# A change to a kernel

A Trainium2 kernel in Tile for eight cores. Each change is traced through the code before it is run; then its result is given, and at the end why.

## The inputs

From the reference program:

~~~python
kernel_name = 'mk_flamingo_gated_d2_seqx_r8_54fc59'
~~~

The reference program's inputs, by name, type and shape, before any split over the cores:

~~~text
x: bfloat16 [8, 128, 256]
fside_S2_0: bfloat16 [128]
ctx_2048: bfloat16 [8, 128, 256]
mask_Bx1x2048_fk1: bfloat16 [8, 1, 256]
g_xattn: bfloat16 [2]
g_ffn: bfloat16 [2]
L0_xattn_k: bfloat16 [16, 256]
L0_ffn_kernel: bfloat16 [256, 256]
L0_ffn_bias: bfloat16 [256]
L1_xattn_Wq: bfloat16 [128, 128]
L1_xattn_bq: bfloat16 [128]
L1_xattn_Wk: bfloat16 [128, 128]
L1_xattn_bk: bfloat16 [128]
L1_xattn_Wv: bfloat16 [128, 128]
L1_xattn_bv: bfloat16 [128]
L1_ffn_gate_w: bfloat16 [8, 256]
L1_ffn_w_gate: bfloat16 [8, 256, 176]
L1_ffn_w_up: bfloat16 [8, 256, 176]
L1_ffn_w_down: bfloat16 [8, 176, 256]
L1_ffn_sw_gate: bfloat16 [256, 704]
L1_ffn_sw_up: bfloat16 [256, 704]
L1_ffn_sw_down: bfloat16 [704, 256]
L1_ffn_shared_gate_w: bfloat16 [256, 1]
~~~

## The kernel

This version passes the check below.

~~~python
import numpy as np
import ml_dtypes
import concourse.bass as bass
from concourse import mybir
BF = mybir.dt.bfloat16
F16 = mybir.dt.float16
F32 = mybir.dt.float32
I8 = mybir.dt.int8
ALU = mybir.AluOpType
ACT = mybir.ActivationFunctionType
AX = mybir.AxisListType
P = 128
D = 256
NH0, HD0 = 16, 8
NH1 = 16
NE, FI, FS = 8, 176, 704
OFF = 1536.0
EPS = 1e-5
def input_shard_spec():
    b = ("core_a", "core_b", "hbm")
    return {
        "x": (b, None, None),
        "ctx_2048": (b, None, None),
        "mask_Bx1x2048_fk1": (b, None, None),
    }
def _const_table():
    c = {}
    p = np.arange(P)
    c["exp"] = (p[:, None] % 32 == np.arange(256)[None, :] // 8).astype(float)
    c["tri"] = (p[:, None] + p[None, :] >= 127).astype(float)
    c["ex2"] = (p[:, None] % 16 == np.arange(P)[None, :] // 8).astype(float)
    c["m16"] = (p[:, None] // 16 == np.arange(8)[None, :]).astype(float)
    z = np.zeros((P, 240))
    for hh in range(2):
        for i in range(8):
            for j in range(8):
                z[hh * 64 + i * 8 + j, 112 + hh * 8 + j] = 1.0
    c["sel"] = z
    c["blk"] = (p[:, None] // 8 == p[None, :] // 8).astype(float)
    c["hm"] = ((p[:, None] // 8) % 4 == np.arange(4)[None, :]).astype(float)
    c["ones"] = np.ones((P, P))
    c["zero"] = np.zeros((P, P))
    off, o, cols = {}, 0, []
    for k, v in c.items():
        off[k] = (o, v.shape[1])
        o += v.shape[1]
        cols.append(v)
    return np.concatenate(cols, 1).astype(ml_dtypes.bfloat16), off
def kernel(tc, ins, outs):
    nc = tc.nc
    table, off = _const_table()
    cdram = nc.inline_tensor(table)
    with tc.sbuf_pool(name="work", bufs=1) as wp:
        def st(shape, dt, name, **kw):
            return wp.tile(shape, dt, name=name, **kw)
        every = st([P, 8, D], BF, "every")
        mine = st([P, D], BF, "mine")
        with tc.manual_schedule():
            _body(tc, nc, ins, st, off, cdram, mine)
        ov = outs[0][:, :, :].rearrange("r p f -> p r f")
        parts = [slice(n, n + 32) for n in range(0, P, 32)]
        with tc.collective(replica_groups=[list(range(8))], shared_outs=[every[:]], sems=len(parts)) as cc:
            for n, hf in enumerate(parts):
                cc.remote_dma_broadcast_einops(every[hf], mine[hf], remote_sem=cc.sems[n], repeat="R p f -> S p R f")
            for n, hf in enumerate(parts):
                cc.wait_inc(cc.sems[n], 16, acquire=[every[hf]])
        for hf in parts:
            nc.sync.dma_start(out=ov[hf], in_=every[hf])
def _body(tc, nc, ins, st, off, cdram, mine):
    V_, S_, G_, T_, SY = nc.vector, nc.scalar, nc.gpsimd, nc.tensor, nc.sync
    x_sb = st([P, D], BF, "x_sb")
    c_sb = st([P, D], BF, "c_sb")
    NC1 = off["sel"][0]
    cst = st([P, NC1], BF, "cst")
    cs2 = st([P, off["zero"][0] - NC1], BF, "cs2")
    T_sb = st([P, NH0, D], BF, "T_sb")
    skip = st([P, 1], BF, "skip")
    gts = st([P, 4], BF, "gts")
    kd = ins["L0_xattn_k"][:, :]
    kscr = nc.dram_tensor("kscr", [8, 384], BF)
    kern = st([P, 2, D], BF, "kern")
    b0 = st([P, D], BF, "b0")
    b0c = st([P, 2], BF, "b0c")
    wqkv = st([P, 3, P], BF, "wqkv")
    bqk = st([P, 2], BF, "bqk")
    bv = st([1, P], BF, "bv")
    ms16 = st([P, 2], BF, "ms16")
    mrow = st([1, D], BF, "mrow")
    gw = st([9, D], BF, "gw")
    wg = st([P, NE, 2, FI], BF, "wg")
    wu = st([P, NE, 2, FI], BF, "wu")
    sg = st([P, 2, FS], BF, "sg")
    su = st([P, 2, FS], BF, "su")
    wd = st([P, 11, D], BF, "wd")
    sd = st([P, 6, D], BF, "sd")
    gx, gf, bb, mk = ins["g_xattn"][:], ins["g_ffn"][:], ins["L0_ffn_bias"][:], ins["mask_Bx1x2048_fk1"][0, 0, :]
    def C(k):
        o, n = off[k]
        return cst[:, o : o + n] if o < NC1 else cs2[:, o - NC1 : o - NC1 + n]
    def load_T(h, src, base, step):
        SY.dma_start(out=T_sb[:, h : h + 4, :], in_=bass.AP(tensor=src.tensor, offset=base, ap=[[1, P], [step, 4], [1, D]]))
    SY.dma_start(out=x_sb[:], in_=ins["x"][0, :, :])
    S_.dma_start(out=c_sb[:], in_=ins["ctx_2048"][0, :, :])
    ks = kscr[:, :]
    SY.dma_start(out=b0[:], in_=bass.AP(tensor=bb.tensor, offset=0, ap=[[0, P], [1, D]]))
    load_T(4, kd, 4 * D - 127, D)
    SY.dma_start(out=cst[:], in_=cdram[:, 0:NC1])
    load_T(8, kd, 8 * D - 127, D)
    SY.dma_start(
        out=bass.AP(tensor=ks.tensor, offset=P, ap=[[4 * 384, 2], [384, 4], [1, D]]),
        in_=bass.AP(tensor=kd.tensor, offset=0, ap=[[12 * D, 2], [D, 4], [1, D]]))
    SY.dma_start(out=kscr[:, 0:P], in_=cdram[0:8, off["zero"][0] : off["zero"][0] + P])
    SY.dma_start(out=kern[:], in_=ins["L0_ffn_kernel"][:, :].rearrange("(c p) f -> p c f", p=P))
    SY.dma_start(out=cs2[:], in_=cdram[:, NC1 : off["zero"][0]])
    SY.dma_start(out=b0c[:], in_=bass.AP(tensor=bb.tensor, offset=0, ap=[[1, P], [P, 2]]))
    load_T(12, ks, 4 * 384 + 1, 384)
    load_T(0, ks, 1, 384)
    for n, k in enumerate(["L1_xattn_Wq", "L1_xattn_Wk", "L1_xattn_Wv"]):
        SY.dma_start(out=wqkv[:, n, :], in_=ins[k][:, :])
    SY.dma_start(out=bqk[:, 0:1], in_=ins["L1_xattn_bq"][:].rearrange("(p o) -> p o", o=1))
    SY.dma_start(out=bqk[:, 1:2], in_=ins["L1_xattn_bk"][:].rearrange("(p o) -> p o", o=1))
    SY.dma_start(out=ms16[:], in_=bass.AP(tensor=mk.tensor, offset=mk.offset, ap=[[1, P], [P, 2]]))
    SY.dma_start(out=bv[:], in_=ins["L1_xattn_bv"][:].rearrange("(o p) -> o p", o=1))
    SY.dma_start(out=gw[0:8, :], in_=ins["L1_ffn_gate_w"][:, :])
    SY.dma_start(out=gw[8:9, :], in_=ins["L1_ffn_shared_gate_w"][:, :].rearrange("d o -> o d"))
    SY.dma_start(out=mrow[:], in_=ins["mask_Bx1x2048_fk1"][0, :, :])
    for w, k in ((wg, "L1_ffn_w_gate"), (wu, "L1_ffn_w_up")):
        SY.dma_start(out=w[:].rearrange("p e c i -> p e (c i)"), in_=ins[k][:, :, :].rearrange("e (p c) i -> p e (c i)", c=2))
    SY.dma_start(out=sg[:], in_=ins["L1_ffn_sw_gate"][:, :].rearrange("(p c) i -> p c i", c=2))
    SY.dma_start(out=su[:], in_=ins["L1_ffn_sw_up"][:, :].rearrange("(p c) i -> p c i", c=2))
    SY.dma_start(out=sd[:, 0:5, :], in_=ins["L1_ffn_sw_down"][0 : 5 * P, :].rearrange("(c p) h -> p c h", p=P))
    SY.dma_start(out=sd[64:P, 5, :], in_=ins["L1_ffn_sw_down"][5 * P : FS, :])
    SY.dma_start(
        out=wd[:], in_=ins["L1_ffn_w_down"][:, :, :].rearrange("e i h -> (e i) h").rearrange("(c p) h -> p c h", p=P)
    )
    nhalf = st([P, 1], F32, "nhalf")
    V_.memset(nhalf[:], -0.5)
    warm = st([P, 1], F32, "warm")
    S_.preload_act_table_set("natural_log_exp_and_others")
    eps = st([P, 1], F32, "eps")
    V_.memset(eps[:], EPS)
    ident = st([P, P], BF, "ident")
    identf = st([P, P], F32, "identf")
    zz = st([P, 2 * D], BF, "zz")
    V_.memset(zz[:], 0.0)
    row = st([1, 3, P], F16, "row")
    V_.memset(row[:, 0, :], 1.0)
    V_.memset(row[:, 1:3, :], -OFF)
    G_.memset(ident[:], 1.0)
    G_.affine_select(
        out=ident[:], in_=ident[:], pattern=[[-1, P]], compare_op=ALU.is_equal, fill=0.0, base=0, channel_multiplier=1)
    G_.dma_start(out=skip[:], in_=ins["fside_S2_0"][:].rearrange("(p o) -> p o", o=1))
    G_.dma_start(out=gts[:, 0:2], in_=bass.AP(tensor=gx.tensor, offset=0, ap=[[0, P], [1, 2]]))
    G_.dma_start(out=gts[:, 2:4], in_=bass.AP(tensor=gf.tensor, offset=0, ap=[[0, P], [1, 2]]))
    V_.tensor_copy(out=identf[:], in_=ident[:])
    ident = ident[:]
    dcol = st([1, 8, 10], BF, "dcol")
    V_.memset(dcol[:], 0.0)
    V_.memset(dcol[:, :, 8:9], 1.0)
    magic = st([P, 1], F32, "magic")
    V_.memset(magic[:], 1.0)
    def chunks(ap):
        return ap.rearrange("p (c m) -> p c m", c=2)
    def pow_rstd(var, rs, scale, nm):
        ve = st([P, 1], F32, "ve" + nm)
        G_.tensor_scalar(out=ve[:], in0=var, scalar1=scale, scalar2=EPS, op0=ALU.mult, op1=ALU.add)
        G_.tensor_tensor(out=rs[:], in0=ve[:], in1=nhalf[:], op=ALU.pow)
    def act_rstd(ss, rs):
        S_.activation(out=rs[:], in_=ss[:], func=ACT.Ln, scale=1.0 / D, bias=eps[:])
        S_.activation(out=rs[:], in_=rs[:], func=ACT.Exp, scale=-0.5)
    ps_yc = tc.psum_pool(name="ps_y", bufs=2)
    ps_y = ps_yc.__enter__()
    with (
        tc.psum_pool(name="ps_t", bufs=1) as ps_t,
        tc.psum_pool(name="ps_w", bufs=2) as ps_w,
    ):
        spare = ps_t.tile([P, 2 * D], F32, name="spare", tag="d")
        def busy(n):
            for _ in range(n):
                T_.matmul(spare[:], zz[:, 0:P], zz[:], start=True, stop=True)
        busy(5)
        T_.matmul(spare[:, 0:D], zz[:, 0:P], zz[:, 0:D], start=True, stop=True)
        s6 = st([P, 6], F32, "s6")
        mv = st([P, 2], F32, "mv")
        V_.bn_stats(out=s6[:], in_=x_sb[:])
        V_.bn_aggr(out=mv[:], in_=s6[:])
        v = st([P, 2, P], F32, "v")
        V_.tensor_scalar(out=v[:], in0=chunks(x_sb[:])[:, :, ::-1], scalar1=mv[:, 0:1], scalar2=None, op0=ALU.subtract)
        am = st([P, 4], F32, "am")
        ami = st([P, 4], F32, "ami")
        V_.tensor_reduce(out=am[:, 2:3], in_=b0[:], axis=AX.X, op=ALU.max, apply_absolute_value=True)
        V_.tensor_scalar(out=am[:, 2:3], in0=am[:, 2:3], scalar1=1.0 / 127.0, scalar2=1e-35, op0=ALU.mult, op1=ALU.max)
        V_.reciprocal(out=ami[:, 2:3], in_=am[:, 2:3])
        r0 = st([P, 1], F32, "r0")
        sr = st([P, 1], F32, "sr")
        pow_rstd(mv[:, 1:2], r0, 1.0, "0")
        vc = st([P, 2, P], F32, "vc")
        vx = st([P, 2, P], F16, "vx")
        G_.tensor_tensor(out=vc[:], in0=v[:][:, :, ::-1], in1=chunks(c_sb[:]), op=ALU.mult)
        G_.tensor_tensor(out=sr[:], in0=skip[:], in1=r0[:], op=ALU.mult)
        G_.tensor_scalar(out=vx[:], in0=vc[:], scalar1=0.0, scalar2=sr[:], op0=ALU.add, op1=ALU.mult)
        gt = st([P, 4], F32, "gt")
        cT_ps = ps_t.tile([P, 2, P], BF, name="cT_ps", tag="a")
        cT = st([P, 2, P], BF, "cT")
        cr = st([P, 2, P], BF, "cr")
        for c in range(2):
            S_.copy(out=cr[:, c, :], in_=chunks(c_sb[:])[:, c, ::-1])
        for c in range(2):
            T_.transpose(cT_ps[:, c, :], cr[:, c, :], ident)
        S_.copy(out=cT[:], in_=cT_ps[:])
        vT_ps = ps_t.tile([P, 2, P], F32, name="vT_ps", tag="b")
        for c in range(2):
            T_.transpose(vT_ps[:, c, :], v[:, c, :], identf[:])
        vT2 = spare[:, 0:D].rearrange("p (c a d) -> p c a d", c=2, a=4)
        for c in range(2):
            T_.transpose(spare[:, c * P : (c + 1) * P], v[:, c, :], identf[:])
        T_.matmul(spare[:, D : 2 * D], zz[:, 0:P], zz[:, 0:D], start=True, stop=True)
        vTs = st([P, 2, 64], F32, "vTs")
        vTv = vTs[:].rearrange("p c (a d) -> p c a d", a=2)
        ex2 = st([P, P], F32, "ex2")
        rm = st([P, 8], F32, "rm")
        rx = st([P, 8], F32, "rx")
        S_.copy(out=ex2[:], in_=C("ex2"))
        S_.copy(out=vTv, in_=vT2[:, :, 0::3, :])
        x1r = st([P, 8, D], F32, "x1r")
        xps = {}
        def expand(t2):
            xps[t2] = xp = ps_w.tile([P, 2, D], F32, name="xp", tag="w")
            for n in range(2):
                eo = off["exp"][0] + n * P
                T_.matmul(xp[:, n, :], cst[16 * t2 : 16 * t2 + 32, eo : eo + P], c_sb[16 * t2 : 16 * t2 + 32, :], start=True, stop=True)
        def evac(t2):
            for n in range(2):
                S_.activation(out=x1r[:, t2 + n, :], in_=xps[t2][:, n, :], func=ACT.Copy, scale=rx[:, t2 + n : t2 + n + 1])
        expand(2)
        kv = st([P, 2, NH0, 8, 8], F16, "kv")
        def mkkv(eng, vT, h0, o, cc=(0, 1)):
            for c in cc:
                eng.tensor_tensor(
                    out=kv[:, c, h0 : h0 + 4, :, :],
                    in0=vT[:, c, o : o + 32].rearrange("p (h i) -> p h i", i=8).unsqueeze(3).to_broadcast([P, 4, 8, 8]),
                    in1=cT[:, c, h0 * 8 : h0 * 8 + 32].rearrange("p (h j) -> p h j", j=8).unsqueeze(2).to_broadcast([P, 4, 8, 8]),
                    op=ALU.mult)
        mkkv(V_, vT_ps, 4, 32, (0,))
        V_.tensor_scalar(out=rm[:], in0=C("m16"), scalar1=r0[:], scalar2=None, op0=ALU.mult)
        mkkv(V_, vT_ps, 4, 32, (1,))
        rx_ps = ps_t.tile([P, 8], F32, name="rx_ps", tag="a")
        T_.matmul(rx_ps[:], ex2[:], rm[:], start=True, stop=True)
        S_.copy(out=rx[:], in_=rx_ps[:])
        evac(2)
        S_.activation(out=gt[:], in_=gts[:], func=ACT.Exp, scale=2.0)
        Tt = st([P, 8, P], BF, "Tt")
        tri = C("tri").unsqueeze(1).to_broadcast([P, 4, P])
        V_.tensor_tensor(out=Tt[:, 0:4, :], in0=T_sb[:, 4:8, 0:P], in1=tri, op=ALU.mult)
        G_.tensor_tensor(out=Tt[:, 4:8, :], in0=T_sb[:, 8:12, 0:P], in1=tri, op=ALU.mult)
        mkkv(V_, vT_ps, 8, 64)
        mkkv(G_, vTs, 12, 32)
        mkkv(G_, vTs, 0, 0)
        yx = st([P, 8, D], F16, "yx")
        def conv(t, y_ps, n):
            for hh in range(2):
                h = 2 * t + hh
                o = y_ps[hh * 64 : hh * 64 + 64, n, :]
                l0 = kv[:, 0, h, :, :].rearrange("p i j -> p (i j)")
                l1 = kv[:, 1, h, :, :].rearrange("p i j -> p (i j)")
                if 4 <= h < 12:
                    tr = Tt[:, h - 4, :]
                    T_.matmul(o[:, 0:P], l0, tr, start=True, stop=False, skip_group_check=True)
                    T_.matmul(o[:, P:D], l0, T_sb[:, h, P:D], start=False, stop=False, skip_group_check=True)
                else:
                    tr = T_sb[:, h, 0:P]
                    T_.matmul(o, l0, T_sb[:, h, :], start=True, stop=False, skip_group_check=True)
                T_.matmul(o[:, P:D], l1, tr, start=False, stop=True, skip_group_check=True)
        def gate2(t, y_ps):
            V_.tensor_tensor(out=yx[:, t : t + 2, :], in0=y_ps[:], in1=x1r[:, t : t + 2, :], op=ALU.mult)
        def gate(t, y_ps, n):
            V_.tensor_tensor(out=yx[:, t, :], in0=y_ps[:, n, :], in1=x1r[:, t, :], op=ALU.mult)
        acc = ps_t.tile([P, D], F32, name="acc", tag="c")
        def gather(t, first=False, last=False):
            so = off["sel"][0] - NC1
            T_.matmul(acc[:], cs2[:, so + 112 - 16 * t : so + 240 - 16 * t], yx[:, t, :], start=first, stop=last)
        def y_tile():
            return ps_y.tile([P, 2, D], F32, name="y_ps")
        expand(4)
        evac(4)
        S_.activation(out=gt[:], in_=gt[:], func=ACT.Ln, bias=magic[:])
        ya = y_tile()
        conv(2, ya, 0)
        conv(3, ya, 1)
        S_ps = ps_t.tile([P, D], F32, name="S_ps", tag="b")
        T_.matmul(S_ps[:], C("blk"), vx[:].rearrange("p c m -> p (c m)"), start=True, stop=True)
        kT = ps_t.tile([P, 2, D], BF, name="kT", tag="a")
        for f in range(2):
            for c in range(2):
                T_.transpose(kT[:, f, c * P : (c + 1) * P], kern[:, c, f * P : (f + 1) * P], ident)
        yb = y_tile()
        conv(4, yb, 0)
        conv(5, yb, 1)
        expand(6)
        lnb = st([P, 1], F32, "lnb")
        S_.activation(out=lnb[:], in_=am[:, 2:3], func=ACT.Ln)
        evac(6)
        S_.activation(out=gt[:], in_=gt[:], func=ACT.Exp, scale=-1.0)
        z = st([P, D], F16, "z")
        gate(2, ya, 0)
        gate(3, ya, 1)
        V_.tensor_tensor(out=z[:], in0=S_ps[:], in1=c_sb[:], op=ALU.mult)
        gate2(4, yb)
        expand(0)
        evac(0)
        S_.activation(out=gt[:], in_=gt[:], func=ACT.Identity, scale=-2.0, bias=magic[:])
        gather(2, first=True)
        T_.matmul(acc[:], ident, z[:], start=False, stop=False)
        ya = y_tile()
        conv(6, ya, 0)
        conv(7, ya, 1)
        gather(3)
        V_.tensor_reduce(out=am[:, 0:2], in_=kT[:], axis=AX.X, op=ALU.max, apply_absolute_value=True)
        V_.tensor_scalar(out=am[:, 0:2], in0=am[:, 0:2], scalar1=1.0 / 127.0, scalar2=1e-35, op0=ALU.mult, op1=ALU.max)
        V_.reciprocal(out=ami[:, 0:2], in_=am[:, 0:2])
        gate2(6, ya)
        yb = y_tile()
        conv(0, yb, 0)
        conv(1, yb, 1)
        gather(4)
        gather(5)
        gather(6)
        gather(7)
        gate(0, yb, 0)
        gate(1, yb, 1)
        gather(0)
        gather(1, last=True)
        x1 = st([P, D], F32, "x1")
        sm1 = st([P, 1], F32, "sm1")
        nm1 = st([P, 1], F32, "nm1")
        xc = st([P, D + 1], F32, "xc")
        G_.memset(xc[:, D : D + 1], 1e-35)
        qt = st([P, 2, D], I8, "qt")
        for f in range(2):
            S_.activation(out=qt[:, f, :], in_=kT[:, f, :], func=ACT.Copy, scale=ami[:, f : f + 1])
        V_.scalar_tensor_tensor(out=x1[:], in0=acc[:], scalar=gt[:, 0:1], in1=x_sb[:], op0=ALU.mult, op1=ALU.add, accum_out=sm1[:])
        V_.tensor_scalar(out=nm1[:], in0=sm1[:], scalar1=-1.0 / D, scalar2=None, op0=ALU.mult)
        qb = st([P, 2], I8, "qb")
        qbi = st([P, 2], BF, "qbi")
        G_.tensor_scalar(out=qb[:], in0=b0c[:], scalar1=ami[:, 2:3], scalar2=-127.0, op0=ALU.mult, op1=ALU.max)
        G_.tensor_copy(out=qbi[:], in_=qb[:])
        kq = st([P, 2, D], F16, "kq")
        for f in range(2):
            G_.tensor_scalar(out=kq[:, f, :], in0=qt[:, f, :], scalar1=am[:, f : f + 1], scalar2=0.0, op0=ALU.mult, op1=ALU.add)
        wT_ps = ps_w.tile([P, 3, P], BF, name="wT_ps", tag="w")
        for n in range(3):
            T_.transpose(wT_ps[:, n, :], wqkv[:, n, :], ident)
        wT = st([P, 3, P], BF, "wT")
        S_.copy(out=wT[:], in_=wT_ps[:])
        kqp = ps_t.tile([P, 2, D], F32, name="kqp", tag="a")
        for f in range(2):
            for c in range(2):
                T_.matmul(kqp[:, c, f * P : (f + 1) * P], kq[:, f, c * P : (c + 1) * P], ident, start=True, stop=True)
        qT_ps = ps_t.tile([P, 2, P], F32, name="qT_ps", tag="b")
        T_.matmul(qT_ps[:], row[:, 0, :], row[:, 1:3, :], start=True, stop=False, skip_group_check=True)
        k_ps = ps_w.tile([P, D], F32, name="k_ps", tag="w")
        T_.matmul(k_ps[:], wT[:, 1, :], c_sb[:], start=True, stop=True)
        b0_ps = ps_w.tile([2, D], F32, name="b0_ps", tag="w")
        for c in range(2):
            T_.matmul(b0_ps[:, c * P : (c + 1) * P], qbi[:, c : c + 1].to_broadcast([P, 2]), ident, start=True, stop=True)
        busy(3)
        rs1 = st([P, 1], F32, "rs1")
        vs1 = st([P, 1], F32, "vs1")
        sq = st([P, D], F32, "sq")
        S_.activation(out=sq[:], in_=x1[:], func=ACT.Square, bias=nm1[:], accum_out=vs1[:])
        sd1 = st([P, 1], F32, "sd1")
        S_.activation(out=sd1[:], in_=vs1[:], func=ACT.Ln, scale=1.0 / D, bias=eps[:])
        sb1 = st([P, 1], F32, "sb1")
        S_.activation(out=sb1[:], in_=sd1[:], func=ACT.Exp, scale=0.5, bias=lnb[:])
        S_.activation(out=rs1[:], in_=sd1[:], func=ACT.Exp, scale=-0.5)
        xcc = st([P, D], F32, "xcc")
        V_.tensor_scalar(out=xc[:, 0:D], in0=x1[:], scalar1=nm1[:], scalar2=1.0 / 127.0, op0=ALU.add, op1=ALU.mult)
        G_.tensor_scalar(out=xcc[:], in0=x1[:], scalar1=nm1[:], scalar2=1.0, op0=ALU.add, op1=ALU.mult)
        a0 = st([P, 4], F32, "a0")
        V_.tensor_reduce(out=a0[:, 0:1], in_=xc[:], axis=AX.X, op=ALU.max, apply_absolute_value=True)
        V_.reciprocal(out=a0[:, 1:2], in_=a0[:, 0:1])
        hl = st([P, 2], BF, "hl")
        iv = st([P, 1], F32, "iv")
        G_.tensor_tensor(out=iv[:], in0=sb1[:], in1=a0[:, 1:2], op=ALU.mult)
        G_.tensor_copy(out=hl[:, 0:1], in_=iv[:])
        G_.tensor_tensor(out=hl[:, 1:2], in0=iv[:], in1=hl[:, 0:1], op=ALU.subtract)
        G_.tensor_scalar(out=a0[:, 2:3], in0=a0[:, 0:1], scalar1=rs1[:], scalar2=gt[:, 2:3], op0=ALU.mult, op1=ALU.mult)
        kqd = st([P, 2, D], F16, "kqd")
        S_.copy(out=kqd[:], in_=kqp[:])
        b0r = st([2, D], BF, "b0r")
        S_.copy(out=b0r[:], in_=b0_ps[:])
        q0 = st([P, D], F16, "q0")
        V_.tensor_scalar(out=q0[:], in0=xcc[:], scalar1=a0[:, 1:2], scalar2=OFF, op0=ALU.mult, op1=ALU.add)
        qT = st([P, 2, P], BF, "qT")
        for c in range(2):
            T_.matmul(qT_ps[:, c, :], q0[:, c * P : (c + 1) * P], ident, start=False, stop=True, skip_group_check=True)
        ivr = st([2, P], BF, "ivr")
        T_.matmul(spare[0:2, 0:P], hl[:], ident, start=True, stop=True)
        S_.copy(out=ivr[:], in_=spare[0:2, 0:P])
        V_.tensor_scalar(out=qT[:], in0=qT_ps[:], scalar1=127.0, scalar2=-127.0, op0=ALU.min, op1=ALU.max)
        qa = st([P, 4], F32, "qa")
        V_.tensor_reduce(out=qa[:, 2:3], in_=k_ps[:], axis=AX.X, op=ALU.max, apply_absolute_value=True)
        y2 = ps_t.tile([P, D], F32, name="y2", tag="c")
        for c in range(2):
            T_.matmul(y2[:], qT[:, c, :], kqd[:, c, :], start=(c == 0), stop=False)
        T_.matmul(y2[:], ivr[:], b0r[:], start=False, stop=True)
        yb16 = st([P, D], BF, "yb16")
        yq = st([P, D], I8, "yq")
        e0 = st([P, 3], F32, "e0")
        V_.tensor_scalar(out=yb16[:], in0=y2[:], scalar1=1.0 / 127.0, scalar2=1e-35, op0=ALU.mult, op1=ALU.max, accum_out=e0[:, 0:1])
        V_.reciprocal(out=e0[:, 1:2], in_=e0[:, 0:1])
        bqkf = st([P, 2], F32, "bqkf")
        hmf = st([P, 2, 4], F32, "hmf")
        ms = st([P, 2], F32, "ms")
        tmr = st([1, D], BF, "tmr")
        negm = st([1, D], BF, "negm")
        V = st([P, 2, NH1, 10], F16, "V")
        msg = st([P, 2], F32, "msg")
        G_.tensor_copy(out=ms[:], in_=ms16[:])
        G_.tensor_tensor(out=msg[:], in0=ms[:], in1=gt[:, 1:2].to_broadcast([P, 2]), op=ALU.mult)
        G_.tensor_copy(out=bqkf[:], in_=bqk[:])
        G_.tensor_copy(out=hmf[:, 0, :], in_=C("hm"))
        G_.tensor_scalar(out=hmf[:, 1, :], in0=hmf[:, 0, :], scalar1=bqkf[:, 1:2], scalar2=None, op0=ALU.mult)
        G_.tensor_tensor(out=e0[:, 2:3], in0=e0[:, 0:1], in1=a0[:, 2:3], op=ALU.mult)
        V_.tensor_scalar(out=yq[:], in0=y2[:], scalar1=e0[:, 1:2], scalar2=0.0, op0=ALU.mult, op1=ALU.max)
        x2 = st([P, D], F32, "x2")
        s62 = st([P, 6], F32, "s62")
        mv2 = st([P, 2], F32, "mv2")
        nm2 = mv2[:, 0:1]
        V_.scalar_tensor_tensor(out=x2[:], in0=yq[:], scalar=e0[:, 2:3], in1=x1[:], op0=ALU.mult, op1=ALU.add)
        V_.bn_stats(out=s62[:], in_=x2[:])
        V_.bn_aggr(out=mv2[:], in_=s62[:])
        ones = C("ones")
        v_ps = ps_w.tile([P, 2, P], F32, name="v_ps", tag="w")
        for c in range(2):
            T_.matmul(v_ps[:, c, :], c_sb[:, c * P : (c + 1) * P], wT[:, 2, :], start=True, stop=False)
            T_.matmul(v_ps[:, c, :], ones[0:1, :], bv[:], start=False, stop=True)
        km = st([P, 4, D], F16, "km")
        for j in range(4):
            S_.activation(out=km[:, j, :], in_=k_ps[:], func=ACT.Identity, scale=hmf[:, 0, j : j + 1], bias=hmf[:, 1, j : j + 1])
        for c in range(2):
            S_.activation(
                out=V[:, c, :, 0:8], in_=v_ps[:, c, :].rearrange("p (h d) -> p h d", d=8), func=ACT.Copy, scale=msg[:, c : c + 1])
            G_.tensor_copy(out=V[:, c, :, 8:9], in_=ms[:, c : c + 1].unsqueeze(2).to_broadcast([P, NH1, 1]))
        gT_ps = ps_t.tile([P, 2, 10], BF, name="gT_ps", tag="a")
        for c in range(2):
            T_.transpose(gT_ps[:, c, 0:9], gw[:, c::2], ident[0:9, 0:9])
        gwT = st([P, 2, 9], BF, "gwT")
        S_.copy(out=gwT[:], in_=gT_ps[:, :, 0:9])
        o_ps = [y_tile()[:].rearrange("p n f -> p (n f)") for g in range(2)]
        ov = [o[:, 0:160].rearrange("p (t h e) -> p t h e", t=2, h=8) for o in o_ps]
        nT_ps = o_ps[0][:, D : 2 * D].rearrange("p (c m) -> p c m", c=2)
        xo = o_ps[1][:, D : 2 * D].rearrange("p (m t) -> p t m", t=2)
        nT = st([P, 2, P], F16, "nT")
        on = st([P, 2, NH1, 8], F16, "on")
        den = st([P, 2, NH1], F32, "den")
        def init(banks=(0, 1)):
            for g in banks:
                T_.matmul(o_ps[g][:], zz[:, 0:P], zz[:], start=True, stop=False, skip_group_check=True)
                for t in range(2):
                    T_.matmul(
                        ov[g][:, t, :, :], tmr[:, t::2], dcol[:], start=False, stop=False, skip_group_check=True)
        n2 = st([P, D], F16, "n2")
        rs2 = st([P, 1], F32, "rs2")
        wqr = st([P, P], F16, "wqr")
        S_.activation(out=rs2[:], in_=mv2[:, 1:2], func=ACT.Ln, bias=eps[:])
        S_.activation(out=rs2[:], in_=rs2[:], func=ACT.Exp, scale=-0.5)
        V_.tensor_scalar(out=n2[:], in0=x2[:], scalar1=nm2, scalar2=None, op0=ALU.subtract)
        G_.tensor_scalar(out=tmr[:], in0=mrow[:], scalar1=-1e38, scalar2=1e38, op0=ALU.mult, op1=ALU.add)
        G_.tensor_scalar(out=tmr[:], in0=tmr[:], scalar1=1.0, scalar2=1e-30, op0=ALU.mult, op1=ALU.add)
        G_.tensor_scalar(out=negm[:], in0=mrow[:], scalar1=-1.0, scalar2=1e6 * np.sqrt(8.0), op0=ALU.add, op1=ALU.mult)
        xlo = st([P, D], F16, "xlo")
        G_.tensor_tensor(out=xlo[:], in0=x2[:], in1=n2[:], op=ALU.subtract)
        cen = st([P, 2 * P], F16, "cen")
        G_.memset(cen[:], -1.0 / D)
        G_.tensor_tensor(out=cen[:, P : 2 * P], in0=cen[:, P : 2 * P], in1=ident, op=ALU.add)
        init()
        def add_x2(w):
            T_.matmul(o_ps[1][:, D : 2 * D], ident, w[:], start=False, stop=False, skip_group_check=True)
        def nt_init():
            for c in range(2):
                T_.matmul(nT_ps[:, c, :], n2[:, c::2], ident, start=False, stop=False, skip_group_check=True)
        V_.tensor_scalar(out=wqr[:], in0=wT[:, 0, :], scalar1=rs2[:], scalar2=None, op0=ALU.mult)
        V_.tensor_scalar(out=qa[:, 3:4], in0=bqkf[:, 1:2], scalar1=-1.0, scalar2=bqkf[:, 1:2], op0=ALU.mult, op1=ALU.max)
        V_.tensor_tensor(out=qa[:, 1:2], in0=qa[:, 2:3], in1=qa[:, 3:4], op=ALU.add)
        q_ps = [ps_t.tile([P, P], F32, name="q_ps" + g, tag=g) for g in "bc"]
        q = st([P, D], F16, "q")
        for t in range(2):
            T_.matmul(q_ps[t][:], wqr[:], n2[:, t::2], start=True, stop=True)
        nt_init()
        V_.tensor_scalar(out=q[:, 0:P], in0=q_ps[0][:], scalar1=bqkf[:, 0:1], scalar2=None, op0=ALU.add)
        S_.activation(out=q[:, P:D], in_=q_ps[1][:], func=ACT.Identity, bias=bqkf[:, 0:1])
    isq = 1.0 / np.sqrt(8.0)
    with (
        tc.psum_pool(name="ps_s", bufs=3, reuse_waits="tile") as ps_s,
        tc.sbuf_pool(name="pp", bufs=3) as pp,
    ):
        NG = 8
        sps, pes = {}, {}
        def scores(k):
            j, gg = k // 2, k % 2
            s_ps = sps[k] = ps_s.tile([P, 2, 2, D], F32, name="s_ps")
            for c in range(2):
                for g2 in range(2):
                    r = 32 * (2 * gg + g2)
                    T_.matmul(s_ps[:, g2, c, :], km[r : r + 32, j, c * P : (c + 1) * P], q[r : r + 32, :], start=True, stop=True)
        def expo(k):
            pe = pes[k] = pp.tile([P, 2, 2, D], BF, name="pe")
            S_.activation(out=pe[:], in_=sps[k][:], func=ACT.Exp, scale=isq)
        def pv(k):
            j, gg = k // 2, k % 2
            for g2 in range(2):
                h = 4 * (2 * gg + g2) + j
                for t in range(2):
                    for c in range(2):
                        T_.matmul(
                            ov[gg][:, t, 4 * g2 + j, 0:9], pes[k][:, g2, c, t * P : (t + 1) * P], V[:, c, h, 0:9],
                            start=False, stop=(c == 1), skip_group_check=True)
        def norm(g, sl):
            n = len(range(*sl.indices(8)))
            hd = slice(8 * g + sl.start, 8 * g + sl.stop, sl.step)
            V_.reciprocal(out=den[:, :, hd], in_=ov[g][:, :, sl, 8:9].rearrange("p t h o -> p t (h o)"))
            V_.tensor_tensor(
                out=on[:, :, hd, :], in0=ov[g][:, :, sl, 0:8], in1=den[:, :, hd].unsqueeze(3).to_broadcast([P, 2, n, 8]), op=ALU.mult)
        def nt_add(js):
            def hv(ap):
                return ap.rearrange("p (a j) d -> p a j d", j=4)[:, :, js, :]
            for t, c in ((0, 0), (1, 1), (0, 1), (1, 0)):
                T_.matmul(
                    hv(nT_ps[:, c, :].rearrange("p (h d) -> p h d", d=8)), cen[:, P : 2 * P] if c == t else cen[:, 0:P], hv(on[:, t, :, :]),
                    start=False, stop=True, skip_group_check=True)
        def nt_copy(js):
            def hv(ap):
                return ap.rearrange("p c (a j d) -> p (c a) j d", a=4, j=4)[:, :, js, :]
            V_.tensor_copy(out=hv(nT[:]), in_=hv(nT_ps))
        def hs(k):
            return k % 2, slice(k // 2, k // 2 + 5, 4)
        qk = st([P, 1], BF, "qk")
        bd = st([1, 1], F32, "bd")
        flag = st([1, 1], mybir.dt.int32, "flag")
        V_.tensor_reduce(out=qa[:, 0:1], in_=q[:], axis=AX.X, op=ALU.max, apply_absolute_value=True)
        V_.tensor_tensor(out=qk[:], in0=qa[:, 0:1], in1=qa[:, 1:2], op=ALU.mult)
        for k in range(3):
            scores(k)
        add_x2(n2)
        add_x2(xlo)
        T_.matmul(o_ps[1][0:1, 160:176], qk[:], C("blk")[:, ::8], start=False, stop=True, skip_group_check=True)
        V_.tensor_reduce(out=bd[:], in_=o_ps[1][0:1, 160:176], axis=AX.X, op=ALU.max)
        V_.tensor_scalar(out=flag[:], in0=bd[:], scalar1=60.0 / isq, scalar2=None, op0=ALU.is_le)
        E = mybir.EngineType
        for k in range(NG - 1):
            expo(k)
            if k == 4:
                ok = nc.values_load(flag[0:1, 0:1], engines=[E.PE, E.DVE, E.Activation, E.Pool, E.SP], min_val=0, max_val=1)
            pv(k)
            if k == 4:
                nt_add(slice(0, 2))
            if k + 3 < NG:
                scores(k + 3)
            if k < NG - 2:
                norm(*hs(k))
            if k == 4:
                nt_copy(slice(0, 2))
        expo(NG - 1)
        with tc.If(ok < 1, preferred_fallthrough_block=False):
            init()
            qm = st([P, 4, D], F16, "qm")
            V_.memset(qm[:], 0.0)
            for a in range(4):
                V_.tensor_copy(out=qm[32 * a : 32 * a + 32, a, :], in_=q[32 * a : 32 * a + 32, :])
            with tc.For_i(0, 4) as j:
                for a in range(4):
                    s_ps = ps_s.tile([P, 2, 2, D], F32, name="s_ps")
                    mx = st([P, 2], F32, "mx", bufs=2)
                    pr = st([P, 2, D], BF, "pr", bufs=2)
                    pT = pes[NG - 1][:, a - 2, :, :] if a >= 2 else st([P, 2, D], BF, "pT", bufs=2)[:]
                    for t in range(2):
                        T_.matmul(s_ps[:, 0, t, :], qm[:, a, t * P : (t + 1) * P], km[:, bass.ds(j, 1), :], start=True, stop=False)
                        T_.matmul(s_ps[:, 0, t, :], ones[0:1, :], negm[:], start=False, stop=True)
                    V_.tensor_reduce(out=mx[:], in_=s_ps[:, 0, :, :], axis=AX.X, op=ALU.max)
                    V_.tensor_scalar(out=mx[:], in0=mx[:], scalar1=-isq, scalar2=None, op0=ALU.mult)
                    for t in range(2):
                        S_.activation(out=pr[:, t, :], in_=s_ps[:, 0, t, :], func=ACT.Exp, scale=isq, bias=mx[:, t : t + 1])
                    for t in range(2):
                        for c in range(2):
                            T_.matmul(s_ps[:, 1, t, c * P : (c + 1) * P], pr[:, t, c * P : (c + 1) * P], ident, start=True, stop=True)
                    for c in range(2):
                        V_.tensor_copy(
                            out=pT[:, c, :].rearrange("p (t m) -> p t m", t=2), in_=s_ps[:, 1, :, c * P : (c + 1) * P])
                    for t in range(2):
                        for c in range(2):
                            T_.matmul(
                                ov[a // 2][:, t, bass.ds(j + 4 * (a % 2), 1), 0:9], pT[:, c, t * P : (t + 1) * P], V[:, c, bass.ds(j + 4 * a, 1), 0:9],
                                start=False, stop=(c == 1), skip_group_check=True)
            for g in range(2):
                norm(g, slice(0, 8, 1))
            nt_init()
            nt_add(slice(0, 2))
            nt_copy(slice(0, 2))
            init((1,))
            add_x2(n2)
            add_x2(xlo)
        norm(*hs(NG - 2))
        pv(NG - 1)
        norm(*hs(NG - 1))
        S_.activation(out=warm[:], in_=nhalf[:], func=ACT.Silu)
        nt_add(slice(2, 4))
        nt_copy(slice(2, 4))
        for t in range(2):
            T_.matmul(
                xo[:, t, :], on[:, t, :, :].rearrange("p h d -> p (h d)"), ident, start=False, stop=True, skip_group_check=True)
        x3 = st([P, D], F32, "x3")
        s63 = st([P, 6], F32, "s63")
        mv3 = st([P, 2], F32, "mv3")
        V_.bn_stats(out=s63[:], in_=o_ps[1][:, D : 2 * D])
        V_.bn_aggr(out=mv3[:], in_=s63[:])
        S_.copy(out=x3[:], in_=o_ps[1][:, D : 2 * D])
    ps_yc.__exit__(None, None, None)
    with (
        tc.psum_pool(name="ps_f", bufs=1, reuse_waits="tile") as ps_f,
        tc.psum_pool(name="ps_g", bufs=2, reuse_waits="tile") as ps_g,
        tc.psum_pool(name="ps_u", bufs=3, reuse_waits="tile") as ps_u,
    ):
        rs = st([P, 3], F32, "rs3")
        ve3 = st([P, 1], F32, "ve3")
        G_.tensor_scalar(out=ve3[:], in0=mv3[:, 1:2], scalar1=1.0, scalar2=EPS, op0=ALU.mult, op1=ALU.add)
        G_.tensor_tensor(out=rs[:, 0:1], in0=ve3[:], in1=nhalf[:], op=ALU.pow)
        fb = ps_f.tile([P, 2 * D], F32, name="fb")
        f_ps, r_ps = fb[:, 0:D], fb[:, 0:9]
        spare = ps_f.tile([P, 2 * D], F32, name="spare", tag="t", bufs=2)
        def busy(n):
            for _ in range(n):
                T_.matmul(spare[:], zz[:, 0:P], zz[:], start=True, stop=True)
        for c in range(2):
            T_.matmul(r_ps, nT[:, c, :], gwT[:, c, :], start=(c == 0), stop=(c == 1))
        m8 = st([P, 8], F32, "m8")
        nb = st([P, 1], F32, "nb")
        th = st([P, 9], F32, "th")
        cw = st([P, 9], F32, "cw")
        comb = st([P, 9], F32, "comb")
        V_.max(out=m8[:], in_=r_ps[:, 0:8])
        V_.tensor_scalar(out=rs[:, 1:2], in0=rs[:, 0:1], scalar1=-0.5, scalar2=None, op0=ALU.mult)
        V_.tensor_scalar(out=nb[:], in0=m8[:, 0:1], scalar1=m8[:, 1:2], scalar2=rs[:, 1:2], op0=ALU.add, op1=ALU.mult)
        n3n = st([P, D], F16, "n3n")
        nTn = st([P, 2, P], F16, "nTn")
        V_.tensor_scalar(out=n3n[:], in0=x3[:], scalar1=mv3[:, 0:1], scalar2=rs[:, 0:1], op0=ALU.subtract, op1=ALU.mult)
        h = st([P, 4, 352], BF, "h")
        hT = st([P, 17, P], BF, "hT")
        gps = {}
        cs0 = [0, P, 2 * P, 3 * P, 4 * P, FS - P]
        def gu(n, what="gu"):
            todo = []
            if "g" in what:
                gps[n, 0] = ps_g.tile([P, 384], F32, name="g_ps")
                todo.append((gps[n, 0], wg, sg))
            if "u" in what:
                gps[n, 2] = ps_u.tile([P, 384], F32, name="u_ps")
                todo.append((gps[n, 2], wu, su))
            for ps, wr, ws in todo:
                if n < 4:
                    for c in range(2):
                        T_.matmul(
                            ps[:, 0:352].rearrange("p (e i) -> p e i", e=2), nT[:, c, :], wr[:, 2 * n : 2 * n + 2, c, :], start=(c == 0), stop=(c == 1))
                else:
                    for i in range(3):
                        o = cs0[3 * (n - 4) + i]
                        for c in range(2):
                            T_.matmul(ps[:, i * P : (i + 1) * P], ws[:, c, o : o + P], nTn[:, c, :], start=(c == 0), stop=(c == 1))
        def silu(n):
            sl = gps[n, 1] = st([P, 384], BF, "sl", bufs=3)
            if n < 4:
                S_.activation(out=sl[:, 0:352], in_=gps[n, 0][:, 0:352], func=ACT.Silu, scale=rs[:, 0:1])
            else:
                S_.activation(out=sl[:], in_=gps[n, 0][:], func=ACT.Silu)
        def hmul(n):
            if n < 4:
                for e in range(2):
                    a, b = 176 * e, 176 * e + 176
                    V_.scalar_tensor_tensor(
                        out=h[:, n, a:b], in0=gps[n, 2][:, a:b], scalar=comb[:, 2 * n + e : 2 * n + e + 1], in1=gps[n, 1][:, a:b],
                        op0=ALU.mult, op1=ALU.mult)
            else:
                o = 11 + 3 * (n - 4)
                V_.tensor_tensor(
                    out=hT[:, o : o + 3, :].rearrange("p k m -> p (k m)"), in0=gps[n, 2][:], in1=gps[n, 1][:], op=ALU.mult)
        ends = [0, 2, 5, 8, 11]
        hf = h[:].rearrange("p n i -> p (n i)")
        tps = {}
        def flip(n):
            t_ps = tps[n] = ps_f.tile([P, 3, P], BF, name="t_ps", tag="t", bufs=2)
            for i in range(ends[n], ends[n + 1]):
                T_.transpose(t_ps[:, i - ends[n], :], hf[:, i * P : (i + 1) * P], ident)
        def fcopy(n, eng):
            lo, hi = ends[n], ends[n + 1]
            eng(out=hT[:, lo:hi, :], in_=tps[n][:, 0 : hi - lo, :])
        def down(n):
            for i in range(ends[n], ends[n + 1]):
                T_.matmul(f_ps, hT[:, i, :], wd[:, i, :], start=(i == 0), stop=(i == 10))
        def sdown(out, n):
            for i in range(3 * n, 3 * n + 3):
                r = slice(64, P) if i == 5 else slice(0, P)
                T_.matmul(out, hT[r, 11 + i, :], sd[r, i, :], start=(i == 0), stop=(i == 5))
        SC, VC = S_.copy, V_.tensor_copy
        gu(0)
        gu(1)
        for c in range(2):
            T_.matmul(spare[:, c * P : (c + 1) * P], n3n[:, c::2], ident, start=True, stop=True)
        S_.activation(out=th[:, 0:8], in_=r_ps[:, 0:8], func=ACT.Tanh, scale=rs[:, 0:1], bias=nb[:])
        silu(0)
        silu(1)
        S_.copy(out=nTn[:], in_=spare[:, 0:D].rearrange("p (c m) -> p c m", c=2))
        V_.tensor_scalar(out=cw[:, 0:8], in0=th[:, 0:8], scalar1=1.0, scalar2=rs[:, 1:2], op0=ALU.add, op1=ALU.mult)
        V_.scalar_tensor_tensor(out=comb[:, 0:8], in0=r_ps[:, 0:8], scalar=m8[:, 1:2], in1=cw[:, 0:8], op0=ALU.is_ge, op1=ALU.mult)
        hmul(0)
        gu(2)
        gu(3, "g")
        flip(0)
        silu(2)
        S_.activation(out=th[:, 8:9], in_=r_ps[:, 8:9], func=ACT.Tanh, scale=rs[:, 1:2])
        fcopy(0, SC)
        hmul(1)
        gu(3, "u")
        flip(1)
        down(0)
        silu(3)
        fcopy(1, SC)
        hmul(2)
        gu(4)
        flip(2)
        down(1)
        silu(4)
        fcopy(2, SC)
        hmul(3)
        gu(5)
        flip(3)
        down(2)
        hmul(4)
        silu(5)
        fcopy(3, SC)
        V_.tensor_scalar(out=cw[:, 8:9], in0=th[:, 8:9], scalar1=-0.5, scalar2=0.5, op0=ALU.mult, op1=ALU.add)
        ng = st([P, 1], F32, "ng")
        V_.tensor_scalar(out=ng[:], in0=gt[:, 3:4], scalar1=-1.0, scalar2=None, op0=ALU.mult)
        V_.tensor_tensor(out=comb[:, 8:9], in0=cw[:, 8:9], in1=gt[:, 3:4], op=ALU.mult)
        s_ps = ps_f.tile([P, D], F32, name="sh_ps", tag="t", bufs=2)
        sdown(s_ps[:], 0)
        down(3)
        hmul(5)
        V_.scalar_tensor_tensor(out=x3[:], in0=f_ps, scalar=ng[:], in1=x3[:], op0=ALU.mult, op1=ALU.add)
        sdown(s_ps[:], 1)
        V_.scalar_tensor_tensor(out=mine[:], in0=s_ps[:], scalar=comb[:, 8:9], in1=x3[:], op0=ALU.mult, op1=ALU.add)
~~~

## The check

Each version is built for the chip and then run in the instruction-level simulator with its race detector on. The run must end, and the outputs must be finite and agree with the reference within bounds. A version can fail by a data race, a semaphore race, a deadlock, NaN or inf, wrong values, a read of memory that it has not written, or a refusal by the build. The simulator fills memory that was never written with NaN and refuses most reads of bytes that still belong to an earlier tile. Tile gives a tile its slot at its first write; tiles of one tag take their slots in the order in which the code first writes them, while other ready work may be reordered; a deadlock over slots is found when the kernel is built.

## Change 1, to the kernel above

~~~diff
--- before.py
+++ after.py
@@ -492,14 +492,14 @@
         S_.activation(out=q[:, P:D], in_=q_ps[1][:], func=ACT.Identity, bias=bqkf[:, 0:1])
     isq = 1.0 / np.sqrt(8.0)
     with (
-        tc.psum_pool(name="ps_s", bufs=3, reuse_waits="tile") as ps_s,
+        tc.psum_pool(name="ps_s", bufs=1, reuse_waits="tile") as ps_s,
         tc.sbuf_pool(name="pp", bufs=3) as pp,
     ):
         NG = 8
         sps, pes = {}, {}
         def scores(k):
             j, gg = k // 2, k % 2
-            s_ps = sps[k] = ps_s.tile([P, 2, 2, D], F32, name="s_ps")
+            s_ps = sps[k] = ps_s.tile([P, 2, 2, D], F32, name="s_ps", tag=f"s{k % 3}")
             for c in range(2):
                 for g2 in range(2):
                     r = 32 * (2 * gg + g2)
@@ -562,6 +562,11 @@
             if k == 4:
                 nt_copy(slice(0, 2))
         expo(NG - 1)
+        idle = ps_s.tile([P, 2, 2, D], F32, name="idle", tag="s2")
+        def fill(n):
+            for _ in range(n):
+                T_.matmul(idle[:, 0, 0, 0:P], zz[:, 0:P], zz[:, 0:P], start=True, stop=True)
+        fill(6)
         with tc.If(ok < 1, preferred_fallthrough_block=False):
             init()
             qm = st([P, 4, D], F16, "qm")
@@ -570,7 +575,7 @@
                 V_.tensor_copy(out=qm[32 * a : 32 * a + 32, a, :], in_=q[32 * a : 32 * a + 32, :])
             with tc.For_i(0, 4) as j:
                 for a in range(4):
-                    s_ps = ps_s.tile([P, 2, 2, D], F32, name="s_ps")
+                    s_ps = ps_s.tile([P, 2, 2, D], F32, name="s_ps", tag="s0")
                     mx = st([P, 2], F32, "mx", bufs=2)
                     pr = st([P, 2, D], BF, "pr", bufs=2)
                     pT = pes[NG - 1][:, a - 2, :, :] if a >= 2 else st([P, 2, D], BF, "pT", bufs=2)[:]
@@ -603,12 +608,14 @@
         norm(*hs(NG - 2))
         pv(NG - 1)
         norm(*hs(NG - 1))
+        fill(6)
         S_.activation(out=warm[:], in_=nhalf[:], func=ACT.Silu)
         nt_add(slice(2, 4))
         nt_copy(slice(2, 4))
         for t in range(2):
             T_.matmul(
                 xo[:, t, :], on[:, t, :, :].rearrange("p h d -> p (h d)"), ident, start=False, stop=True, skip_group_check=True)
+        fill(3)
         x3 = st([P, D], F32, "x3")
         s63 = st([P, 6], F32, "s63")
         mv3 = st([P, 2], F32, "mv3")
~~~

### Trace

1. The diff, hunk by hunk.
 - `ps_s` goes from `bufs=3` to `bufs=1`.
 - `scores(k)` tiles gain `tag=f"s{k % 3}"`.
 - After `expo(NG - 1)`, a tile `idle` of `[P, 2, 2, D]` F32 with tag "s2" is added, along with `fill(n)`, which issues n matmuls of `zz` by `zz` into `idle[:, 0, 0, 0:P]`. `fill(6)` follows.
 - The fallback loop's `s_ps` gets `tag="s0"`.
 - `fill(6)` is added after `norm(*hs(NG - 1))`, and `fill(3)` after the `xo` matmuls.

2. PSUM space. Each `[P, 2, 2, D]` F32 tile takes 2*2*256*4 = 4096 bytes per partition, which is two banks. Tags s0, s1 and s2 with one buffer each take six banks. `ps_y` has two buffers of `[P, 2, D]` F32, 2048 bytes each, so two banks. The sum is 8 banks, or 16 KiB, exactly what PSUM has. The previous pool held three slots of one tag, also six banks. No untagged tile remains in `ps_s`: the three allocation sites are `scores`, `idle` and the fallback `s_ps`, all tagged within s0 to s2. The space is unchanged.

3. Rotation of scores. k = 0..7 gives s0, s1, s2, s0, s1, s2, s0, s1. That is the sequence that three rotating slots would give. `scores(3)` is issued in trip k = 0 after `expo(0)` and `pv(0)`; it needs s0 free, that is `expo(0)` finished, and `pv(0)` on the tensor queue already waits for `pe` of that `expo(0)`. In the middle, trip k = 3 issues `scores(6)` on s0, freed by `expo(3)`. The last, in trip k = 4, is `scores(7)` on s1, freed by `expo(4)`. Each release comes from an instruction whose own inputs were issued earlier, so no cycle forms.

4. Could `idle` take a slot still being read? The last user of s2 before it is `scores(5)`, whose tile is read only by `expo(5)`. `expo(5)` is written in trip 5, before `idle`. The first write to `idle` must wait for that read. On the tensor queue `pv(5)` comes before `fill(6)` and needs `pes[5]`, the output of `expo(5)`, so the awaited event is already past. `sps[7]` lies on s1 and `sps[6]` on s0, so neither later `expo` reads an `idle` bank.

5. Operands of `fill`. `zz` is `[P, 2 * D]` BF, written whole by `V_.memset(zz[:], 0.0)` in the single-buffer `work` pool, and it is still used by `init()` inside the fallback. Stationary `[128, 128]` and moving `[128, 128]` yield `[128, 128]` F32, 512 bytes inside one bank. Every matmul has `start=True, stop=True`, so none depends on an old bit or on old PSUM data. Zero times zero stays finite.

6. Do the `start=True` matmuls harm another accumulation group? The Trainium skill's PSUM page says that the first matmul of a group clears written-bits over the whole 2 KiB bank on the quadrants it touches. The open groups at that time are in `o_ps[0]` and `o_ps[1]`, which belong to `ps_y` and have banks of their own. The first bank of s2 holds `idle` alone. The sums in `ov`, `nT_ps` and `xo` keep their bits.

7. Bank conflict with another engine. While `fill` runs, `expo(7)` on ScalarE may still be reading s1; VectorE in `norm` and `nt_copy` reads `o_ps`. Neither is an `idle` bank. The PSUM page makes the same bank and quadrant the condition for a collision, and step 4 ordered the last former reader of s2. Between successive fills the writer is TensorE alone, on full-height operands rather than different row tiles; the page states that matmuls complete in program order.

8. The fallback body, now with one slot instead of three. The trip for a = 0 writes `s_ps[:, 0, t, :]`, VectorE reduces it, ScalarE takes `Exp`, TensorE writes `s_ps[:, 1, ...]` from `pr`, VectorE copies to `pT`, and TensorE runs the last matmuls from `pT`. For a = 1 the first score matmul needs the VectorE copies of a = 0 to be done; those copies need only matmuls already issued. So a = 0..3 run one after another, and j = 1 begins after the loop's back edge. At entry, the former tile of s0 is `sps[6]`, read by `expo(6)` in trip 6, before the `If`. Is any tile held on s0 while the body asks for it? No: `idle`, which does stay alive across the `If`, holds s2, which the body never asks for. Had the loop kept a common tag with `idle`, this would be different; the printed tag is "s0".

9. `idle` across the branch. It is first written before the `If` and again after it, by TensorE in both places, and both lie outside the block. Whether or not the branch is taken, the slot belongs to the same tile. `o_ps` has the same life across the block, and its waits do not involve s2.

10. The later fills. The one after `norm(*hs(NG - 1))` stands between `pv(7)` and `nt_add(slice(2, 4))`. It reads only `zz`, so it does not wait for `norm`; `nt_add` still waits for `on` as before. `fill(3)` follows the `xo` matmuls; VectorE `bn_stats` waits for `xo`, and the fills merely run beside it in other banks.

11. Closing of the pool. The next pools `ps_f`, `ps_g` and `ps_u` reuse these banks. Their first writes are matmuls: `r_ps` into `fb`, `gu(0)`, `gu(1)` and the transposed `n3n` into `spare`, all on TensorE after `fill(3)`. Against the writes of `idle` the order is that of one queue, and the readers wait on those new matmuls. Nothing reads `idle`, so no stale value can reach an output, and no wait on a reader is missing.

12. Weighing. The riskiest new access is the first `fill(6)` into s2, where a score tile has just lived; it is closed by `expo(5)` having been awaited by `pv(5)` on the same tensor queue. The choice of s0 for the fallback and s2 for `idle` keeps the long-lived tile away from the loop. The arithmetic that reaches the output is untouched. The forecast is that the version passes; the remaining doubt is a builder check on a tile that is never read.

Verdict before the run: it passes the check (chance of passing: 90 in 100).

### Result

The version passed the check.

## Why change 1 passed

A near version deadlocked:

~~~text
concourse.bass_interp.DeadlockException: Deadlock detected!
Tile s_ps_704 (needed by I-679, BassTileConditionalBlock from kernel.py::570) is waiting for a slot of tag 's_ps' (without tag= or offset=, a tile's tag is its name) of pool 'ps_s' (bufs=3); only 1 of that tag's slots is held (by s_ps_672), but this control-flow block can't start until as many are free as its body uses.
If the tiles on a line above must be live at the same time, raise bufs= for their tag or give some of them another tag.
Core 0, ins I-806, InstReciprocal from kernel.py::522 deadlocked waiting for instruction I-790, InstReciprocal from kernel.py::522 to complete in instruction I-806
[cut]
~~~

From that version to this one:

~~~diff
--- before.py
+++ after.py
@@ -493,5 +493,5 @@
     isq = 1.0 / np.sqrt(8.0)
     with (
-        tc.psum_pool(name="ps_s", bufs=3, reuse_waits="tile") as ps_s,
+        tc.psum_pool(name="ps_s", bufs=1, reuse_waits="tile") as ps_s,
         tc.sbuf_pool(name="pp", bufs=3) as pp,
     ):
@@ -500,5 +500,5 @@
         def scores(k):
             j, gg = k // 2, k % 2
-            s_ps = sps[k] = ps_s.tile([P, 2, 2, D], F32, name="s_ps")
+            s_ps = sps[k] = ps_s.tile([P, 2, 2, D], F32, name="s_ps", tag=f"s{k % 3}")
             for c in range(2):
                 for g2 in range(2):
@@ -563,5 +563,5 @@
                 nt_copy(slice(0, 2))
         expo(NG - 1)
-        idle = ps_s.tile([P, 2, 2, D], F32, name="s_ps")
+        idle = ps_s.tile([P, 2, 2, D], F32, name="idle", tag="s2")
         def fill(n):
             for _ in range(n):
@@ -576,5 +576,5 @@
             with tc.For_i(0, 4) as j:
                 for a in range(4):
-                    s_ps = ps_s.tile([P, 2, 2, D], F32, name="s_ps")
+                    s_ps = ps_s.tile([P, 2, 2, D], F32, name="s_ps", tag="s0")
                     mx = st([P, 2], F32, "mx", bufs=2)
                     pr = st([P, 2, D], BF, "pr", bufs=2)
~~~

The likeliest place to break was the slot that `idle` keeps across `tc.If`. `idle` is first written before the block and written again after it by `fill(6)` and `fill(3)`, so its slot cannot be released before the block starts. The fallback body asks for `s_ps` slots inside that block.

What keeps it right is the pair of tags: `idle` has `tag="s2"`, the body `tag="s0"`. The s0 slot was last held by `sps[6]`, read by `expo(6)` ahead of the `If`, so the block finds its one slot free.

In the near version `idle` had `name="s_ps"` and no tag, so it shared the three-slot tag 's_ps' with the body. The message states the rule: the "control-flow block can't start until as many are free as its body uses". With one slot held by s_ps_672, which must be `idle`, the only tile of that tag used again after the block, fewer slots were free than the body uses. The block could not start, while `idle` needed its slot past the block. The separate tags remove that cycle.

Space is unchanged: three one-buffer tags of 4096 bytes are six banks, plus two for `ps_y`. `scores` still cycles over three slots through `k % 3`, and `expo(5)` is the last reader of s2 before `idle` is written.

On a chip. No chip run of this version is shown, and a pass in the simulator leaves that open.

The trace in hindsight. The forecast was right. Step 8 decided it: it asked whether a tile is held on s0 when the body wants it, and noted that a tag shared with `idle` "would be different". The near version's deadlock bears that out; the trace did not state the rule that a block needs its slots free before it starts. Steps 2 to 4 recount correctly: 4096 bytes per tile, eight banks, and s2 last read by `expo(5)`. Step 12's doubt, "a builder check on a tile that is never read", is settled by the pass.

To carry over. When a PSUM tile is written both before and after a `tc.If`, check that its tag is not one the block's body needs so many slots of that the held one is missed, since the block waits for all its slots before starting.
